# A change to a kernel

A Trainium2 kernel in raw Bass. Each change is traced through the code before it is run; then its result is given, and at the end why.

## The inputs

From the reference program:

~~~python
kernel_name = 'mk_xattn_ffn_d2_seqx_r8_ad4d0c'
~~~

The reference program's inputs, by name, type and shape:

~~~text
x: float32 [2, 512, 128]
ctx_1024: float32 [2, 77, 128]
mask_BxS2_bk0: bool [2, 77]
L0_xattn_Wq: float32 [128, 128]
L0_xattn_Wk: float32 [128, 128]
L0_xattn_Wv: float32 [128, 128]
L0_xattn_Wo: float32 [128, 128]
L0_ffn_W1: float32 [8, 512, 128]
L0_ffn_W2: float32 [8, 128, 512]
L0_ffn_Wr: float32 [8, 128]
L1_xattn_rms_scale: float32 [128]
L1_xattn_q_w: float32 [4, 128, 32]
L1_xattn_kv_w: float32 [2, 1, 128, 32]
L1_xattn_out_w: float32 [4, 32, 128]
L1_ffn_W: float32 [128, 128]
L1_ffn_Wp: float32 [32, 128]
L1_ffn_bp: float32 [32]
L1_ffn_sim: float32 [32, 4]
L1_ffn_temp: float32 [1]
L1_ffn_Wd0: float32 [1, 128]
L1_ffn_Wu0: float32 [128, 1]
L1_ffn_Wd1: float32 [2, 128]
L1_ffn_Wu1: float32 [128, 2]
L1_ffn_Wd2: float32 [4, 128]
L1_ffn_Wu2: float32 [128, 4]
L1_ffn_Wd3: float32 [8, 128]
L1_ffn_Wu3: float32 [128, 8]
~~~

## The kernel

This version passes the check below. Parts that the changes do not touch are left out, as marked.

~~~python
import concourse.bass as bass
from concourse import mybir
from contextlib import ExitStack
P = 128
B, S, D = 2, 512, 128
NT = S // P
TILES = B * NT
KC = 77
KCP = 80
H0, HD0 = 16, 8
GH = 4
G0 = H0 // GH
SETS = H0 // GH
VS = GH * HD0
VM = VS + GH + VS
VW = GH * (VM + HD0)
H1, HD1 = 4, 32
E, F = 8, 512
FC = F // P
E1 = 4
RANKS = [1, 2, 4, 8]
RSUM = sum(RANKS)
PROJ = 32
LAG = 4
NH = 2 * LAG
UE = B * FC
US = 2 * UE
PAIRS = E // 2
NEVER = -(2.0 ** 100)
CLAMP = 4.605170185988091
LAYERS = 4
def columns(*widths):
    out, at = {}, 0
    for name, n in widths:
        out[name] = slice(at, at + n)
        at += n
    return out, at
# ... lines 38 to 43 left out
def fused_layers(nc, x, ctx_nat, ctx_t, mask, c0, w0, c1, w1, moe, out):
# ... lines 45 to 47 left out
    ALU = mybir.AluOpType
    ACT = mybir.ActivationFunctionType
    AX = mybir.AxisListType
    with ExitStack() as ctx:
        def sb(name, shape, dt=fp32):
            return ctx.enter_context(nc.sbuf_tensor(name, shape, dt))
        def sem(name):
            return ctx.enter_context(nc.semaphore(name))
        def sems(name, n=B):
            return [sem(f"{name}{k}") for k in range(n)]
        PS = ctx.enter_context(nc.psum_tensor("PS", [P, 8, 512], fp32))
        C0s = sb("C0s", [P, C0W]); W0s = sb("W0s", [P, W0W])
        C1s = sb("C1s", [P, C1W]); W1s = sb("W1s", [P, W1W])
        ident = C0s[:, C0["ident"]]
        identr = sb("identr", [P, P], f32r)
        X = sb("X", [P, TILES, D])
        Z = sb("Z", [P, TILES, D])
        stats = sb("stats", [P, TILES, 6]); mv = sb("mv", [P, TILES, 2])
        rstd = sb("rstd", [P, TILES]); ve = sb("ve", [P, TILES]); mhalf = sb("mhalf", [P, TILES]); one = sb("one", [P, 1])
        ZT = sb("ZT", [P, B * S])
# ... lines 68 to 70 left out
        negm = sb("negm", [P, B, NT, G0, GH])
        mcat = sb("mcat", [P, B, NT, P], f32r)
        rs = sb("rs", [P, SETS, NT, GH])
        On = sb("On", [P, NT, D])
# ... lines 75 to 77 left out
        PT = shared[0:KC, 2464:5536].rearrange("p (u j n) -> p u j n", u=3, j=2)
        Osb = shared[0:VM, 5536:7584].rearrange("p (s n) -> p s n", s=SETS)
        Vp = sb("Vp", [P, B, SETS, VW], f32r)
        Zhi = sb("Zhi", [P, B * S], f32r); Zlo = sb("Zlo", [P, B * S], f32r)
        Wraw = sb("Wraw", [P, 2, 2, F]); Whi = sb("Whi", [P, 2, 2, F], f32r); Wlo = sb("Wlo", [P, 2, 2, F], f32r)
        Sf = sb("Sf", [P, LAG, S])
        Hhi = Qaug[:, :, :, :].rearrange("p b g n -> p (b g) n")
# ... lines 85 to 118 left out
        stats_ok = sems("stats_ok"); rstd_ok = sems("rstd_ok"); z_ok = sems("z_ok"); zt_ps = sems("zt_ps"); zt_ok = sems("zt_ok"); x_ok = sems("x_ok")
        consts = sem("consts"); idr_ok = sem("idr_ok"); kones = sem("kones"); gsel_ok = sem("gsel_ok")
        k_ps = sem("k_ps"); k_full = sem("k_full"); k_hi = sem("k_hi"); k_ok = sems("k_ok"); v_ps = sem("v_ps"); v_clear = sem("v_clear"); v_hi = sem("v_hi"); v_ok = sem("v_ok")
        q_ps = sem("q_ps"); q_hi = sem("q_hi"); q_ok = sem("q_ok")
        nat_ps = sem("nat_ps"); nat_max = sem("nat_max"); m_cat = sem("m_cat"); m_ps = sem("m_ps"); m_ok = sem("m_ok")
        sc_ps = sem("sc_ps"); exp_ok = sem("exp_ok"); pt_hi = sems("pt_hi"); pt_lo = sems("pt_lo"); pv_ok = sem("pv_ok"); acc_sb = sem("acc_sb")
        on_ps = sem("on_ps"); on_ok = sem("on_ok"); ont_ps = sem("ont_ps"); ont_ok = sem("ont_ok"); proj_ps = sem("proj_ps")
# ... lines 126 to 142 left out
        QBANK = (1, 2, 3, 0)
        QBANK1 = ((3, 2), (5, 4))
        BANKS = ((6, 7, 0, 1), (4, 5, 2, 3))
        def tiles(b):
            return slice(b * NT, (b + 1) * NT)
        def tokens(b):
            return slice(b * S, (b + 1) * S)
        block = ctx.enter_context(nc.Block())
        @block.sync
        def _(sp):
            def part(cols):
                return w0[:, cols]
            sp.dma_start(X[:, tiles(0), :], x_d[:, tiles(0), :]).then_inc(ld_x[0], 16)
            sp.dma_start(W0s[:, W0["q"]], part(W0["q"])).then_inc(ld_wq, 16)
            sp.dma_start(X[:, tiles(1), :], x_d[:, tiles(1), :]).then_inc(ld_x[1], 16)
            sp.dma_start(W0s[:, W0["v"].start:W0["o"].stop], part(slice(W0["v"].start, W0["o"].stop))).then_inc(ld_wvo, 16)
            sp.dma_start(C1s[:, :], c1).then_inc(ld_c1, 16)
            sp.dma_start(W1s[:, :], w1).then_inc(ld_w1, 16)
            sp.dma_start(ctxn[:, :, :], ctx_nat).then_inc(ld_ctxn, 16)
            sp.dma_start(maskw[:, :], mask).then_inc(ld_mask, 16)
            for k in range(2):
                sp.dma_start(Wraw[:, k, :, :], moe[k]).then_inc(ld_moe[k], 16)
            with sp.Fori(1, PAIRS) as i:
                for k in range(2):
                    sp.wait_ge(w_down[k], i)
                    sp.dma_start(Wraw[:, k, :, :], moe[2 * i + k]).then_inc(ld_moe[k], 16)
            for b in range(B):
                sp.wait_ge(x_ok[b], LAYERS)
                sp.dma_start(out_d[:, tiles(b), :], X[:, tiles(b), :]).then_inc(stored, 16)
            sp.wait_ge(stored, 16 * B)
        @block.gpsimd
        def _(pool):
            def link(ins, count=[0]):
                count[0] += 1
                ins.then_inc(pool_step, 1)
                pool.wait_ge(pool_step, count[0])
            def inverse_root(layer, b):
                pool.wait_ge(stats_ok[b], layer + 1)
                nc.gpsimd.tensor_tensor(rstd[:, tiles(b)], ve[:, tiles(b)], mhalf[:, tiles(b)], ALU.pow).then_inc(rstd_ok[b], 1)
                pool.wait_ge(rstd_ok[b], layer + 1)
            def split_weights(i, k, half, ready, n):
                pool.wait_ge(ld_moe[k], 16 * i + 16)
                if ready:
                    pool.wait_ge(*ready)
                hi, lo, raw = Whi[:, k, half, :], Wlo[:, k, half, :], Wraw[:, k, half, :]
                nc.gpsimd.tensor_tensor(hi, raw, one[:, :].broadcast_to([P, F]), ALU.mult).then_inc(w_hi, 1)
                pool.wait_ge(w_hi, 4 * i + n + 1)
                done = (w_up, w_down)[half][k]
                nc.gpsimd.tensor_tensor(lo, raw, hi.bitcast(fp32), ALU.subtract).then_inc(done, 1)
                pool.wait_ge(done, i + 1)
# ... lines 193 to 199 left out
            pool.wait_ge(ld_id, 16)
            nc.gpsimd.tensor_copy(identr[:, :], ident).then_inc(idr_ok, 1)
            pool.wait_ge(idr_ok, 1)
            inverse_root(0, 1)
            nc.gpsimd.memset(mcat[:, :, :, :].bitcast(fp32), 0.0).then_inc(consts, 1)
            pool.wait_ge(consts, 1)
            nc.gpsimd.memset(Hlo[:, :, :].bitcast(fp32), 0.0).then_inc(consts, 1)
            pool.wait_ge(consts, 2)
            nc.gpsimd.memset(more_parts[:, :, :].bitcast(fp32), 0.0).then_inc(consts, 1)
            pool.wait_ge(consts, 3)
            split_weights(0, 0, 0, None, 0)
            split_weights(0, 1, 0, None, 1)
# ... lines 212 to 217 left out
            def probs_low(u):
                pool.wait_ge(pt_hi[0], u + 1)
                nc.gpsimd.tensor_tensor(PTlo[u % 3][0:KC, 0, :], PT[:, u % 3, 0, :], PThi[u % 3][0:KC, 0, :].bitcast(fp32), ALU.subtract).then_inc(pt_lo[0], 1)
                pool.wait_ge(pt_lo[0], u + 1)
# ... lines 222 to 233 left out
            def gate_picker(i, k, ready):
                if ready:
                    pool.wait_ge(*ready)
                nc.gpsimd.tensor_tensor(gsel[:, k, :], C1s[0:2 * E, bass.ds(C1["gsel"].start + (2 * i + k) * P, P)],
                                        one[0:2 * E, :].broadcast_to([2 * E, P]), ALU.mult).then_inc(gsel_ok, 1)
                pool.wait_ge(gsel_ok, 2 * i + k + 1)
# ... lines 240 to 256 left out
            def proj_norms(b):
                pool.wait_ge(pss_ok, b + 1)
                nc.gpsimd.tensor_tensor(rn[:, b, :], ss[:, b, :], mhalf[:, 0:NT], ALU.pow).then_inc(prn_ok, 1)
                pool.wait_ge(prn_ok, b + 1)
# ... lines 261 to 265 left out
        def _(act):
# ... lines 267 to 270 left out
            def copy(to, source):
                return nc.scalar.activation(to, source, ACT.Copy)
            def zt_copy(layer, b, bank):
                act.wait_ge(zt_ps[b], layer + 1)
                copy(ZT[:, tokens(b)], PS[:, bank, :]).then_inc(zt_ok[b], 1)
            def q_high(b, g):
                act.wait_ge(q_ps, G0 * b + g + 1)
                copy(Qaug[0:96, b, g, :], PS[0:96, QBANK[g], :]).then_inc(q_hi, 1)
            def k_high(b):
                act.wait_ge(k_full, b + 1)
                copy(Kaug[0:96, b, :, :], Kf[:, b, :, :, :].rearrange("p g i k -> p g (i k)")).then_inc(k_hi, 1)
            def m_rows(b):
                act.wait_ge(m_ps, b + 1)
                for g in range(G0):
                    copy(Qaug[96:P, b, g, :], PS[32 * g:32 * g + 32, 4, :]).then_inc(m_ok, 1)
# ... lines 286 to 298 left out
            def acc_copy(b, s):
                act.wait_ge(pv_ok, 8 * b + 2 * (s + 1))
                if b:
                    act.wait_ge(on_ps, s + 1)
                copy(Osb[:, s, :], PS[0:VM, 6 + s % 2, :]).then_inc(acc_sb, 1)
            def out_copy(b, bank):
                act.wait_ge(ont_ps, b + 1)
                copy(OnT[:, :], PS[:, bank, :]).then_inc(ont_ok, 1)
            def z_split(b, bank):
                act.wait_ge(zt_ps[b], 2)
                copy(ZT[:, tokens(b)], PS[:, bank, :]).then_inc(zt_ok[b], 1)
                copy(Zhi[:, tokens(b)], PS[:, bank, :]).then_inc(z_hi, 1)
# ... lines 311 to 325 left out
            m_rows(0)
            act.wait_ge(consts, 3)
            for hp in range(8):
                exps(0, hp)
# ... lines 330 to 359 left out
            def half_tanh(b):
                act.wait_ge(margin, b + 1)
                nc.scalar.activation(gw[:, b, 0, :], gw[:, b, 0, :], ACT.Tanh, scale=0.5).then_inc(gw_ok, 1)
            def gate_rows(b):
                act.wait_ge(gt_ps, b + 1)
                copy(gT[:, tokens(b)], PS[0:2 * E, 7 - b, :]).then_inc(gt_ok, 1)
            def gate_copy(i, b):
                act.wait_ge(gate_ps, 4 * i + 2 * b + 1)
                act.wait_ge(y_used, 4 * i + 2 * b + 1)
                copy(Gs[:, 0, :], PS[:, 6, :]).then_inc(gate_sb[0], 1)
            for j in range(LAG):
                if j == 2:
                    half_tanh(0)
                    out_copy(1, 7)
                hidden(0, j, True)
            for j in range(US):
                hidden(j + LAG >= US, (j + LAG) % US, j + LAG < US)
# ... lines 377 to 397 left out
            def q1_high(b):
                act.wait_ge(q1_rot, b + 1)
                copy(Q1hi[:, tokens(b)], Qr[:, b, 0:S]).then_inc(q1_hi, 1)
            def exp1(b, t):
                act.wait_ge(sub1_ok[b], t + 1)
                nc.scalar.activation(Pn1[:, b, t, :], Pn1[:, b, t, :], ACT.Exp, scale=float(HD1) ** -0.5).then_inc(exp1_ok[b], 1)
            def turned_copy(b, t):
                act.wait_ge(tr1_ps[b], t + 1)
                if t >= 2:
                    act.wait_ge(pv1_ok[b], t - 1)
                copy(PT1[:, b, t % 2, :], PS[0:KC, BANKS[b][0], :]).then_inc(pt1_ok[b], 1)
            def out1_copy(b):
                act.wait_ge(ont1_ps, b + 1)
                copy(OnT1[:, b, :], PS[:, BANKS[b][3], :]).then_inc(ont1_ok, 1)
            def low_rank_exp(b):
                act.wait_ge(d_ok, b + 1)
                nc.scalar.activation(ex[:, b, :, :], ex[:, b, :, :], ACT.Exp).then_inc(ex_ok, 1)
            def gated_down_copy(b):
                act.wait_ge(gd_ps, b + 1)
                copy(gdT[:, b, :], PS[0:RSUM, BANKS[b][2], :]).then_inc(gdt_ok, 1)
# ... lines 418 to 446 left out
        def _(dve):
            def link(ins, count=[0]):
                count[0] += 1
                ins.then_inc(dve_step, 1)
                dve.wait_ge(dve_step, count[0])
# ... lines 452 to 462 left out
            def norm_apply(layer, b):
                dve.wait_ge(rstd_ok[b], layer + 1)
                for t in range(b * NT, (b + 1) * NT):
                    last = nc.vector.tensor_scalar(Z[:, t, :], X[:, t, :], mv[:, t, 0:1], rstd[:, t:t + 1],
                                                   ALU.subtract, ALU.mult)
                last.then_inc(z_ok[b], 1)
            def add_to_x(b, bank):
                nc.vector.tensor_tensor(X[:, tiles(b), :], PS[:, bank, :].rearrange("p (t d) -> p t d", d=D),
                                        X[:, tiles(b), :], ALU.add).then_inc(x_ok[b], 1)
            def k_block(b, g):
                dve.wait_ge(k_ps, g // 2 + 1)
                src = PS[0:96, 6 + g // 2, (g % 2) * B * KC + b * KC:(g % 2) * B * KC + (b + 1) * KC]
                ins = nc.vector.tensor_tensor(Kf[:, b, g, :, :], src.unsqueeze(1).broadcast_to([96, GH, KC]),
                                              C0s[0:96, C0["block"]].rearrange("p (i k) -> p i k", i=GH), ALU.mult)
                if g == G0 - 1:
                    ins.then_inc(k_full, 1)
            def k_low():
                dve.wait_ge(k_hi, 1)
                lo = Kaug[64:96, 0, :, :]
                nc.vector.tensor_tensor(lo, Kf[64:96, 0, :, :, :].rearrange("p g i k -> p g (i k)"), lo.bitcast(fp32), ALU.subtract).then_inc(k_ok[0], 1)
            def q_low(b, g):
                dve.wait_ge(q_hi, G0 * b + g + 1)
                lo = Qaug[32:64, b, g, :]
                nc.vector.tensor_tensor(lo, PS[32:64, QBANK[g], :], lo.bitcast(fp32), ALU.subtract).then_inc(q_ok, 1)
            def nat(b, n):
                u = 8 * b + n
                t, gp = n // 2, n % 2
                bank = (4, 6)[n % 2] if b == 0 else 4
                dve.wait_ge(nat_ps, u + 1)
                nc.vector.tensor_reduce(negm[:, b, t, 2 * gp:2 * gp + 2, :],
                                        PS[:, bank:bank + 2, 0:GH * KC].rearrange("p g (i k) -> p g i k", i=GH),
                                        AX.X, ALU.max, negate=True).then_inc(nat_max, 1)
            def max_parts(b):
                dve.wait_ge(nat_max, 8 * (b + 1))
                dve.wait_ge(consts, 1)
                parts = mcat[:, b, :, :].rearrange("p t (g c) -> p t g c", g=G0)
                for part in (0, 1):
                    for t in range(NT):
# ... lines 501 to 520 left out
            def v_low():
                dve.wait_ge(v_hi, B)
                for b in range(B):
                    heads = Vp[0:KC, b, :, :].rearrange("p s (i c) -> p s i c", i=GH)
                    nc.vector.tensor_tensor(heads[:, :, :, VS + GH:VS + GH + HD0], PS[0:KC, 5, b * D:(b + 1) * D].rearrange("p (s i c) -> p s i c", s=SETS, c=HD0),
                                            heads[:, :, :, 0:HD0].bitcast(fp32), ALU.subtract).then_inc(v_ok, 1)
            def probs_parts(u):
                if u == 0:
                    dve.wait_ge(consts, 3)
                dve.wait_ge(exp_ok, u + 1)
                if u >= 3:
# ... lines 532 to 536 left out
            def z_low(b, bank):
                dve.wait_ge(z_hi, b + 1)
                dve.wait_ge(zt_ok[b], 2)
                nc.vector.tensor_tensor(Zlo[:, tokens(b)], PS[:, bank, :], Zhi[:, tokens(b)].bitcast(fp32),
                                        ALU.subtract).then_inc(zsplit_ok, 1)
            def context_norms():
                dve.wait_ge(ld_ctxn, 16)
                link(nc.vector.tensor_tensor(mn[:, :, :], ctxn[:, :, :], ctxn[:, :, :], ALU.mult))
                link(nc.vector.reduce_sum(cstat[:, :], mn[:, :, :], AX.X))
                nc.vector.tensor_scalar(cstat[:, :], cstat[:, :], 1.0 / D, 1e-6, ALU.mult, ALU.add).then_inc(c_ss, 1)
# ... lines 547 to 556 left out
            def mask_rows():
                dve.wait_ge(ld_mask, 16)
                link(nc.vector.tensor_copy(keep[:, :, :], maskw[:, :].bitcast(u8).rearrange("p (b k) -> p b k", b=B)[:, :, 0:KC]))
                link(nc.vector.memset(onesf[:, :], 1.0))
                link(nc.vector.tensor_copy(onesr[:, :], onesf[:, :]))
                nc.vector.tensor_scalar(fill[:, :, :].rearrange("p b (i k) -> p b i k", i=H1), keep[:, :, :].unsqueeze(2).broadcast_to([1, B, H1, KC]),
                                        -1.0, -NEVER, ALU.add, ALU.mult).then_inc(fill_ok, 1)
            def context_rows():
                dve.wait_ge(c_rms, 1)
                for b in range(B):
                    last = nc.vector.tensor_scalar(mn[:, b, :], ctxn[:, b, :], crms[:, b:b + 1], None, ALU.mult)
                last.then_inc(mn_ok, 1)
# ... lines 569 to 576 left out
            def key_blocks():
                dve.wait_ge(kv1_read, 1)
                link(nc.vector.tensor_tensor(Kr[:, 0, :, :], Kr[:, 0, :, :], Kr[:, 1, :, :], ALU.add))
                link(nc.vector.tensor_tensor(Kb[:, :, :, :], Kr[:, 0, :, :].unsqueeze(2).broadcast_to([P, B, H1, KC]),
                                             C1s[:, C1["block"]].rearrange("p (i k) -> p i k", i=H1).unsqueeze(1).broadcast_to([P, B, H1, KC]), ALU.mult))
            def key_parts():
                whole = Kb[:, :, :, :].rearrange("p b i k -> p b (i k)")
                link(nc.vector.tensor_copy(Kbhi[:, :, :], whole))
                nc.vector.tensor_tensor(Kblo[:, :, :], whole, Kbhi[:, :, :].bitcast(fp32), ALU.subtract).then_inc(k1_ok, 1)
            def directions():
                dve.wait_ge(sim_rn, 1)
                dve.wait_ge(t_exp, 1)
                link(nc.vector.tensor_scalar(sims[:, :], sims[:, :], tscale[:, :], None, ALU.mult))
                link(nc.vector.tensor_tensor(simn[:, :, :], W1s[:, W1["sim"]].rearrange("p (e n) -> p e n", e=E1),
                                             sims[:, :].unsqueeze(2).broadcast_to([P, E1, PROJ]), ALU.mult))
# ... lines 592 to 644 left out
            def logits_copy(b, bank):
                dve.wait_ge(lg_ps, b + 1)
                nc.vector.tensor_copy(Lg[:, tiles(b), :], PS[:, bank, 0:NT * E].rearrange("p (t e) -> p t e", e=E)).then_inc(lg_read, 1)
                dve.wait_ge(lg_read, b + 1)
            def choose(b, n):
                def bc(ap):
                    return ap.unsqueeze(2).broadcast_to([P, NT, E])
# ... lines 652 to 657 left out
                link(nc.vector.tensor_tensor(tied, row, bc(top[:, b, n, :]), ALU.is_equal))
                link(nc.vector.tensor_tensor(tied, tied, C1s[:, C1["tie8"]].unsqueeze(1).broadcast_to([P, NT, E]), ALU.mult))
                link(nc.vector.tensor_reduce(tiem[:, tiles(b)], tied, AX.X, ALU.max))
                link(nc.vector.tensor_tensor(pick[:, b, n, :, :], tied, bc(tiem[:, tiles(b)]), ALU.is_equal))
            def weigh(b):
                def bc(ap):
                    return ap.unsqueeze(2).broadcast_to([P, NT, E])
                dve.wait_ge(gw_ok, b + 1)
                nc.vector.tensor_scalar(gw[:, b, 1, :], gw[:, b, 0, :], -0.5, 0.5, ALU.mult, ALU.add)
                link(nc.vector.tensor_scalar(gw[:, b, 0, :], gw[:, b, 0, :], 0.5, 0.5, ALU.mult, ALU.add))
                g = gate[:, tiles(b), :]
                nc.vector.tensor_tensor(g, pick[:, b, 0, :, :], bc(gw[:, b, 0, :]), ALU.mult)
                link(nc.vector.tensor_tensor(tie[:, tiles(b), :], pick[:, b, 1, :, :], bc(gw[:, b, 1, :]), ALU.mult))
                link(nc.vector.tensor_tensor(g, g, tie[:, tiles(b), :], ALU.add))
                link(nc.vector.tensor_copy(gcat[:, tiles(b), 0:E], g))
                nc.vector.tensor_tensor(gcat[:, tiles(b), E:2 * E], g, gcat[:, tiles(b), 0:E].bitcast(fp32), ALU.subtract).then_inc(gcat_ok, 1)
            def hidden_low(i, j):
                dve.wait_ge(h_hi, US * i + j + 1)
                nc.vector.tensor_tensor(Hlo[:, j % NH, :], Sf[:, j % LAG, :], Hhi[:, j % NH, :].bitcast(fp32), ALU.subtract).then_inc(h_ok, 1)
            def gated(i, n):
                b, k = n // 2, n % 2
                if k == 0:
                    dve.wait_ge(gate_sb[0], 2 * i + b + 1)
                else:
                    dve.wait_ge(gate_ps, 4 * i + n + 1)
                    nc.vector.tensor_copy(Gs[:, 1, :], PS[:, 7, :]).then_inc(gate_sb[1], 1)
                    dve.wait_ge(gate_sb[1], 2 * i + b + 1)
                dve.wait_ge(down_ok, US * i + FC * (n + 1))
                nc.vector.tensor_tensor(Yg[:, :], PS[:, 4 + k, :], Gs[:, k, :], ALU.mult).then_inc(y_used, 1)
                dve.wait_ge(y_used, 4 * i + n + 3)
                acc = Yacc[:, tokens(b)]
                nc.vector.tensor_tensor(acc, acc, Yg[:, :], ALU.add).then_inc(y_added, 1)
                dve.wait_ge(y_added, 4 * i + n + 1)
            normalise(1, 0, 4)
            logits_copy(0, 4)
            choose(0, 0)
            normalise(1, 1, 6)
            choose(0, 1)
            hidden_low(0, 0)
            hidden_low(0, 1)
            weigh(0)
            hidden_low(0, 2)
            dve.wait_ge(proj_ps, 2)
            add_to_x(1, 6)
            norm_stats(1, 1)
            hidden_low(0, 3)
            for j in range(US):
                hidden_low(j + LAG >= US, (j + LAG) % US)
                if j == 0:
                    norm_apply(1, 1)
                if j == 3:
                    gated(0, 0)
                    z_low(1, 0)
                    logits_copy(1, 3)
                if j == 5:
                    choose(1, 0)
                if j == 6:
                    choose(1, 1)
                if j == 7:
                    gated(0, 1)
                if j == 10:
                    weigh(1)
                if j == 14:
                    gated(0, 2)
                if j == 15:
                    gated(0, 3)
                    directions()
            with dve.Fori(1, PAIRS - 1) as i:
                for j in range(US):
                    hidden_low(i + (j + LAG) // US, (j + LAG) % US)
                    if j % FC == FC - 1:
                        gated(i, j // FC)
            for j in range(US):
                if j + LAG < US:
                    hidden_low(PAIRS - 1, j + LAG)
                if j % FC == FC - 1:
                    gated(PAIRS - 1, j // FC)
                if j == 9:
                    dve.wait_ge(y_ps, 1)
                    add_to_x(0, BANKS[0][1])
                    norm_stats(2, 0)
                if j == 10:
                    norm_apply(2, 0)
            def rotate(b):
                for n, table in enumerate(("qcos", "qsin")):
                    dve.wait_ge(q1_ps, 2 * b + n + 1)
                    last = nc.vector.tensor_tensor(Qr[:, b, n * S:(n + 1) * S], PS[:, QBANK1[b][n], :], C1s[:, C1[table]], ALU.mult)
                link(last)
                nc.vector.tensor_tensor(Qr[:, b, 0:S], Qr[:, b, 0:S], Qr[:, b, S:2 * S], ALU.add).then_inc(q1_rot, 1)
            def q1_low(b):
                dve.wait_ge(q1_hi, b + 1)
                nc.vector.tensor_tensor(Q1lo[:, tokens(b)], Qr[:, b, 0:S], Q1hi[:, tokens(b)].bitcast(fp32), ALU.subtract).then_inc(q1_ok, 1)
            def subtract_max(b, t):
                dve.wait_ge(nat1_ps[b], t + 1)
                got = PS[:, BANKS[b][2 + t % 2], 0:H1 * KC].rearrange("p (i k) -> p i k", i=H1)
                link(nc.vector.tensor_reduce(mx1[:, b, t, :], got, AX.X, ALU.max))
                nc.vector.tensor_tensor(Pn1[:, b, t, :].rearrange("p (i k) -> p i k", i=H1), got,
                                        mx1[:, b, t, :].unsqueeze(2).broadcast_to([P, H1, KC]), ALU.subtract).then_inc(sub1_ok[b], 1)
            def sums(b, t):
                dve.wait_ge(exp1_ok[b], t + 1)
                return nc.vector.reduce_sum(rs1[:, b, t, :], Pn1[:, b, t, :].rearrange("p (i k) -> p i k", i=H1), AX.X)
            def reciprocals(b):
                link(sums(b, NT - 1))
                link(nc.vector.reciprocal(rs1[:, b, :, :], rs1[:, b, :, :]))
            def normalise1(b):
                dve.wait_ge(pv1_ok[b], NT)
                nc.vector.tensor_tensor(On1[:, b, :, :].rearrange("p t (h d) -> p t h d", d=HD1),
                                        PS[:, BANKS[b][1], :].rearrange("p (t h d) -> p t h d", t=NT, h=H1),
                                        rs1[:, b, :, :].unsqueeze(3).broadcast_to([P, NT, H1, HD1]), ALU.mult).then_inc(on1_ok[b], 1)
            def residual1(b):
                dve.wait_ge(proj1_ps, b + 1)
                add_to_x(b, BANKS[b][1])
            def bc4(ap):
                return ap.unsqueeze(2).broadcast_to([P, NT, E1])
            def project(b):
                dve.wait_ge(pd_ps, b + 1)
                got = PS[:, BANKS[b][3], 0:NT * (PROJ + RSUM)].rearrange("p (t c) -> p t c", t=NT)
                link(nc.vector.tensor_tensor(pj[:, b, :, :], got[:, :, 0:PROJ], W1s[:, W1["bp"]].unsqueeze(1).broadcast_to([P, NT, PROJ]), ALU.add))
                link(nc.vector.tensor_tensor(sq[:, b, :, 0, :], pj[:, b, :, :], pj[:, b, :, :], ALU.mult))
                link(nc.vector.reduce_sum(ss[:, b, :], sq[:, b, :, 0, :], AX.X))
                nc.vector.tensor_scalar_max(ss[:, b, :], ss[:, b, :], 1e-24).then_inc(pss_ok, 1)
                nc.vector.tensor_copy(dn[:, b, :, :], got[:, :, PROJ:PROJ + RSUM])
            def match(b):
                link(nc.vector.tensor_tensor(sq[:, b, :, :, :], pj[:, b, :, :].unsqueeze(2).broadcast_to([P, NT, E1, PROJ]),
                                             simn[:, :, :].unsqueeze(1).broadcast_to([P, NT, E1, PROJ]), ALU.mult))
                link(nc.vector.reduce_sum(lg[:, b, :, :], sq[:, b, :, :, :], AX.X))
            def margins(b):
                dve.wait_ge(prn_ok, b + 1)
                link(nc.vector.tensor_tensor(lg[:, b, :, :], lg[:, b, :, :], bc4(rn[:, b, :]), ALU.mult))
                link(nc.vector.reduce_max(mx[:, b, :], lg[:, b, :, :], AX.X))
                nc.vector.tensor_tensor(ex[:, b, :, :], lg[:, b, :, :], bc4(mx[:, b, :]), ALU.subtract).then_inc(d_ok, 1)
            def choose_one(b):
                link(nc.vector.tensor_tensor(eq[:, b, :, :], lg[:, b, :, :], bc4(mx[:, b, :]), ALU.is_equal))
                link(nc.vector.tensor_tensor(eq[:, b, :, :], eq[:, b, :, :], C1s[:, C1["tie4"]].unsqueeze(1).broadcast_to([P, NT, E1]), ALU.mult))
                link(nc.vector.reduce_max(mx[:, b, :], eq[:, b, :, :], AX.X))
                link(nc.vector.tensor_tensor(eq[:, b, :, :], eq[:, b, :, :], bc4(mx[:, b, :]), ALU.is_equal))
                dve.wait_ge(ex_ok, b + 1)
                link(nc.vector.reduce_sum(lw[:, b, :], ex[:, b, :, :], AX.X))
                link(nc.vector.reciprocal(lw[:, b, :], lw[:, b, :]))
                link(nc.vector.tensor_tensor(eq[:, b, :, :], eq[:, b, :, :], bc4(lw[:, b, :]), ALU.mult))
                c = 0
                for e, r in enumerate(RANKS):
                    part = dn[:, b, :, c:c + r]
                    last = nc.vector.tensor_tensor(part, part, eq[:, b, :, e:e + 1].broadcast_to([P, NT, r]), ALU.mult)
                    c += r
                last.then_inc(gd_ok, 1)
            def finish(b):
                dve.wait_ge(f_ps, b + 1)
                add_to_x(b, BANKS[b][1])
            def second_residual():
                dve.wait_ge(y_ps, 2)
                add_to_x(1, BANKS[1][1])
            rotate(0)
            second_residual()
            q1_low(0)
            norm_stats(2, 1)
            norm_apply(2, 1)
            subtract_max(0, 0)
            subtract_max(0, 1)
            sums(0, 0)
            subtract_max(0, 2)
            sums(0, 1)
            subtract_max(0, 3)
            sums(0, 2)
            reciprocals(0)
            rotate(1)
            q1_low(1)
            normalise1(0)
            subtract_max(1, 0)
            sums(1, 0)
            subtract_max(1, 1)
            residual1(0)
            norm_stats(3, 0)
            subtract_max(1, 2)
            sums(1, 1)
            subtract_max(1, 3)
            norm_apply(3, 0)
            sums(1, 2)
            reciprocals(1)
            normalise1(1)
            project(0)
            residual1(1)
            norm_stats(3, 1)
            match(0)
            margins(0)
            norm_apply(3, 1)
            choose_one(0)
            project(1)
            match(1)
            finish(0)
            margins(1)
            choose_one(1)
            finish(1)
        @block.tensor
        def _(pe):
            def transposes(layer, b, bank):
                pe.wait_ge(z_ok[b], layer + 1)
                for t in range(NT):
                    last = nc.tensor.transpose(PS[:, bank, t * P:(t + 1) * P], Z[:, b * NT + t, :], ident)
                last.then_inc(zt_ps[b], 1)
            def q_proj(b, g):
                pe.wait_ge(zt_ok[b], 1)
                if b:
                    pe.wait_ge(q_ok, g + 1)
                nc.tensor.matmul(PS[0:96, QBANK[g], :], W0s[:, W0["q"]][:, 96 * g:96 * g + 96],
                                 ZT[:, tokens(b)], start=True, stop=True).then_inc(q_ps, 1)
            def nat(b, n):
                t, gp = n // 2, n % 2
                if b == 0:
                    bank = (4, 6)[n % 2]
                    if n < 2:
                        pe.wait_ge(q_ok, 2 * n + 2)
                    if n >= 2:
                        pe.wait_ge(nat_max, n - 1)
                else:
                    bank = 4
                    pe.wait_ge(nat_max, 8 + n)
                for g in (2 * gp, 2 * gp + 1):
                    last = nc.tensor.matmul(PS[:, bank + g % 2, 0:GH * KC], Qaug[0:96, b, g, t * P:(t + 1) * P],
                                            Kaug[0:96, b, g, :], start=True, stop=True)
                last.then_inc(nat_ps, 1)
            def max_rows(b):
                pe.wait_ge(m_cat, b + 1)
                pe.wait_ge(idr_ok, 1)
                for t in range(NT):
                    last = nc.tensor.matmul(PS[:, 4, t * P:(t + 1) * P], mcat[:, b, t, :], identr[:, :], start=True, stop=True)
                last.then_inc(m_ps, 1)
            def scores(b, hp):
                u = 8 * b + hp
                if hp % 2 == 0:
                    pe.wait_ge(m_ok, G0 * b + hp // 2 + 1)
                if u >= 2:
                    pe.wait_ge(exp_ok, u - 1)
                for j in range(2):
                    g, i = (2 * hp + j) // GH, (2 * hp + j) % GH
                    last = nc.tensor.matmul(PS[0:KC, 2 * (u % 2) + j, :], Kaug[:, b, g, i * KC:(i + 1) * KC],
                                            Qaug[:, b, g, :], start=True, stop=True)
                last.then_inc(sc_ps, 1)
            def values(b, hp):
                u, s = 8 * b + hp, hp // 2
                pe.wait_ge(pt_lo[0], u + 1)
                pe.wait_ge(pt_lo[1], u + 1)
                if hp % 2 == 0 and SETS * b + s >= 2:
                    pe.wait_ge(acc_sb, SETS * b + s - 1)
                for j in range(2):
                    i = (2 * hp + j) % GH
                    stationary = Vp[:, b, s, VM * i:VM * (i + 1)]
                    nc.tensor.matmul(PS[0:VM, 6 + s % 2, :], stationary, PThi[u % 3][:, j, :], start=(i == 0), stop=False)
                    last = nc.tensor.matmul(PS[0:VM, 6 + s % 2, :], stationary, PTlo[u % 3][:, j, :], start=False, stop=(i == GH - 1))
                last.then_inc(pv_ok, 1)
            def out_turn(b, s, bank):
                pe.wait_ge(acc_sb, SETS * b + s + 1)
                for t in range(NT):
                    at = 72 * t + (VS + GH) * (s % 2)
                    last = nc.tensor.matmul(PS[:, bank, at:at + VS + GH], Osb[:, s, t * P:(t + 1) * P], C0s[0:VM, C0["fold"]], start=True, stop=True)
                last.then_inc(on_ps, 1)
            def out_back(b, bank):
                pe.wait_ge(on_ok, 2 * b + 2)
                for t in range(NT):
                    last = nc.tensor.transpose(PS[:, bank, t * P:(t + 1) * P], On[:, t, :], ident)
                last.then_inc(ont_ps, 1)
            def out_proj(b, bank):
                pe.wait_ge(ont_ok, b + 1)
                for t in range(NT):
                    last = nc.tensor.matmul(PS[:, bank, t * P:(t + 1) * P], OnT[:, t * P:(t + 1) * P], W0s[:, W0["o"]],
                                            start=True, stop=True)
                last.then_inc(proj_ps, 1)
            def router(b, bank):
                pe.wait_ge(zt_ok[b], 2)
                for t in range(NT):
                    last = nc.tensor.matmul(PS[:, bank, t * E:(t + 1) * E], ZT[:, b * S + t * P:b * S + (t + 1) * P], W1s[:, W1["r"]], start=True, stop=True)
                last.then_inc(lg_ps, 1)
            pe.wait_ge(ld_wk, 16)
            pe.wait_ge(ld_ctx, 16)
            for g in range(G0):
                last = nc.tensor.matmul(PS[0:96, 6 + g // 2, (g % 2) * B * KC:(g % 2 + 1) * B * KC],
                                        W0s[:, W0["k"]][:, 96 * g:96 * g + 96], ctxT[:, :], start=True, stop=True)
                if g % 2:
                    last.then_inc(k_ps, 1)
            pe.wait_ge(ld_id, 16)
            transposes(0, 0, 0)
            pe.wait_ge(ld_wq, 16)
            for g in range(G0):
                q_proj(0, g)
            pe.wait_ge(ld_wvo, 16)
            for b in range(B):
                last = nc.tensor.matmul(PS[0:KC, 5, b * D:(b + 1) * D], ctxT[:, b * KC:(b + 1) * KC], W0s[:, W0["v"]],
                                        start=True, stop=True)
            last.then_inc(v_ps, 1)
            transposes(0, 1, 4)
            pe.wait_ge(k_ok[0], 1)
            pe.wait_ge(zt_ok[1], 1)
            pe.wait_ge(v_ok, B)
            for n in range(8):
                if n == 1:
                    pe.wait_ge(k_full, 2)
                nat(0, n)
                if n % 2:
                    q_proj(1, n // 2)
            max_rows(0)
            pe.wait_ge(q_ok, 2 * G0)
            pe.wait_ge(kones, 1)
            pe.wait_ge(k_ok[1], 1)
            for hp in range(8):
                scores(0, hp)
                if hp == 0:
                    pe.wait_ge(m_ok, G0)
                nat(1, hp)
                if hp >= 3:
                    values(0, hp - 3)
            values(0, 5)
            values(0, 6)
            max_rows(1)
            out_turn(0, 0, 5)
            out_turn(0, 1, 5)
            values(0, 7)
            for hp in range(8):
                scores(1, hp)
                if hp >= 3:
                    values(1, hp - 3)
                if hp == 1:
                    pe.wait_ge(on_ok, 1)
                    out_turn(0, 2, 5)
                    out_turn(0, 3, 5)
                if hp == 2:
                    out_back(0, 5)
                if hp == 0:
                    pe.wait_ge(m_ok, 2 * G0)
                    pe.wait_ge(mn_ok, 1)
                    for b in range(B):
                        last = nc.tensor.transpose(PS[:, 4, b * KC:(b + 1) * KC], mn[:, b, :], ident[0:KC, 0:KC])
                    last.then_inc(mn_ps, 1)
                if hp == 1:
                    pe.wait_ge(w1s_ok, 1)
                    pe.wait_ge(mnt_ok, 1)
                    for n, name in enumerate(("k", "krot")):
                        nc.tensor.matmul(PS[:, 4, n * B * KC:(n + 1) * B * KC], W1s[:, W1[name]], mnT[:, :, :].rearrange("p b k -> p (b k)"), start=True, stop=True)
                    at = 2 * B * KC
                    for b in range(B):
                        last = nc.tensor.matmul(PS[0:KC, 4, at + b * HD1:at + (b + 1) * HD1], mnT[:, b, :], W1s[:, W1["v"]], start=True, stop=True)
                    last.then_inc(kv1_ps, 1)
                if hp == 3:
                    pe.wait_ge(kv1_read, 1)
                    out_proj(0, 4)
                if hp == 6:
                    transposes(1, 0, 5)
                if hp == 7:
                    out_turn(1, 0, 4)
            values(1, 5)
            values(1, 6)
            out_turn(1, 1, 4)
            values(1, 7)
            pe.wait_ge(on_ok, 3)
            router(0, 4)
            def gate_rows(b):
                pe.wait_ge(gcat_ok, b + 1)
                for t in range(NT):
                    last = nc.tensor.matmul(PS[0:2 * E, 7 - b, t * P:(t + 1) * P], gcat[:, b * NT + t, :], identr[:, :], start=True, stop=True)
                last.then_inc(gt_ps, 1)
            def gate_spread(i, n):
                b, k = n // 2, n % 2
                if b == 0:
                    pe.wait_ge(gsel_ok, 2 * i + k + 1)
                nc.tensor.matmul(PS[:, 6 + k, :], gsel[:, k, :], gT[:, tokens(b)], start=True, stop=True).then_inc(gate_ps, 1)
            def three(to, half, k, c, right_hi, right_lo, start, stop):
                hi, lo = Whi[:, k, half, c * P:(c + 1) * P], Wlo[:, k, half, c * P:(c + 1) * P]
                nc.tensor.matmul(to, hi, right_hi, start=start, stop=False)
                nc.tensor.matmul(to, lo, right_hi, start=False, stop=False)
                return nc.tensor.matmul(to, hi, right_lo, start=False, stop=stop)
            def up(i, j, first=False):
                b, k, c = j // (2 * FC), j // FC % 2, j % FC
                if b == 0 and c == 0:
                    pe.wait_ge(w_up[k], i + 1)
                if not first:
                    pe.wait_ge(silu_ok, US * i + j - LAG + 1)
                three(PS[:, j % LAG, :], 0, k, c, Zhi[:, tokens(b)], Zlo[:, tokens(b)], True, True).then_inc(h_ps, 1)
            def down(i, j):
                b, k, c = j // (2 * FC), j // FC % 2, j % FC
                if b == 0 and c == 0:
                    pe.wait_ge(w_down[k], i + 1)
                pe.wait_ge(h_ok, US * i + j + 1)
                if c == 0:
                    pe.wait_ge(y_used, 4 * i + j // FC + 1)
                three(PS[:, 4 + k, :], 1, k, c, Hhi[:, j % NH, :], Hlo[:, j % NH, :], c == 0, c == FC - 1).then_inc(down_ok, 1)
            pe.wait_ge(zsplit_ok, 1)
            pe.wait_ge(exp_ok, 16)
            up(0, 0, True)
            out_turn(1, 2, 6)
            out_turn(1, 3, 6)
            up(0, 1, True)
            up(0, 2, True)
            up(0, 3, True)
            out_back(1, 7)
            pe.wait_ge(lg_read, 1)
            down(0, 0)
            out_proj(1, 6)
            for j in range(US):
                if j:
                    down(0, j)
                if j == 7:
                    pe.wait_ge(silu_ok, 2 * FC)
                    router(1, 3)
                    pe.wait_ge(zsplit_ok, 2)
                    for n in range(2 * FC, 2 * FC + LAG):
                        if n % LAG == 3:
                            pe.wait_ge(lg_read, 2)
                        up(0, n)
                elif not LAG <= j < 2 * FC:
                    up(j + LAG >= US, (j + LAG) % US)
                if j == 2:
                    gate_rows(0)
                if j == 4:
                    pe.wait_ge(gt_ok, 1)
                    pe.wait_ge(x_ok[1], 1)
                    gate_spread(0, 0)
                if j == 5:
                    pe.wait_ge(silu_ok, LAG + 1)
                    transposes(1, 1, 0)
                if j == 6:
                    gate_spread(0, 1)
                if j == 13:
                    gate_rows(1)
                if j == 14:
                    pe.wait_ge(gt_ok, 2)
                    gate_spread(0, 2)
                if j == 15:
                    gate_spread(0, 3)
            with pe.Fori(1, PAIRS - 1) as i:
                for j in range(US):
                    down(i, j)
                    up(i + (j + LAG) // US, (j + LAG) % US)
                    if j % FC == 1:
                        gate_spread(i, j // FC)
            def y_back(b, bank):
                pe.wait_ge(y_added, 4 * PAIRS - 2 * (1 - b))
                for t in range(NT):
                    last = nc.tensor.transpose(PS[:, bank, t * P:(t + 1) * P], Yacc[:, b * S + t * P:b * S + (t + 1) * P], ident)
                last.then_inc(y_ps, 1)
            for j in range(US):
                down(PAIRS - 1, j)
                if j + LAG < US:
                    up(PAIRS - 1, j + LAG)
                if j % FC == 1 and j < 13:
                    gate_spread(PAIRS - 1, j // FC)
                if j == 10:
                    y_back(0, BANKS[0][1])
                if j == 13:
                    pe.wait_ge(x_ok[0], 2)
                    gate_spread(PAIRS - 1, 3)
                if j == 14:
                    pe.wait_ge(silu_ok, PAIRS * US - FC + 1)
                    transposes(2, 0, 0)
            def q1_proj(b, n):
                pe.wait_ge(zt_ok[b], 3)
                pe.wait_ge(x_ok[b], 2)
                nc.tensor.matmul(PS[:, QBANK1[b][n], :], W1s[:, W1[("q", "qrot")[n]]], ZT[:, tokens(b)], start=True, stop=True).then_inc(q1_ps, 1)
            def nat1(b, t):
                if t == 0:
                    pe.wait_ge(q1_ok, b + 1)
                    pe.wait_ge(fill_ok, 1)
                    pe.wait_ge(k1_ok, 1)
                    if b:
                        pe.wait_ge(q1_rot, 1)
                if t >= 2:
                    pe.wait_ge(sub1_ok[b], t - 1)
                to = PS[:, BANKS[b][2 + t % 2], 0:H1 * KC]
                at = slice(b * S + t * P, b * S + (t + 1) * P)
                nc.tensor.matmul(to, Q1hi[:, at], Kbhi[:, b, :], start=True, stop=False)
                nc.tensor.matmul(to, Q1hi[:, at], Kblo[:, b, :], start=False, stop=False)
                nc.tensor.matmul(to, Q1lo[:, at], Kbhi[:, b, :], start=False, stop=False)
                nc.tensor.matmul(to, onesr[:, :], fill[:, b, :], start=False, stop=True).then_inc(nat1_ps[b], 1)
            def turn(b, t):
                pe.wait_ge(exp1_ok[b], t + 1)
                if t:
                    pe.wait_ge(pt1_ok[b], t)
                elif b == 0:
                    pe.wait_ge(y_used, 4 * PAIRS + 2)
                for h in range(H1):
                    last = nc.tensor.transpose(PS[0:KC, BANKS[b][0], h * P:(h + 1) * P], Pn1[:, b, t, h * KC:(h + 1) * KC], ident)
                last.then_inc(tr1_ps[b], 1)
            def values1(b, t):
                pe.wait_ge(pt1_ok[b], t + 1)
                for h in range(H1):
                    at = t * P + h * HD1
                    last = nc.tensor.matmul(PS[:, BANKS[b][1], at:at + HD1], PT1[:, b, t % 2, h * P:(h + 1) * P],
                                            V1[:, b, :], start=True, stop=True)
                last.then_inc(pv1_ok[b], 1)
            def out1_back(b):
                pe.wait_ge(on1_ok[b], 1)
                for t in range(NT):
                    last = nc.tensor.transpose(PS[:, BANKS[b][3], t * P:(t + 1) * P], On1[:, b, t, :], ident)
                last.then_inc(ont1_ps, 1)
            def out1_proj(b):
                pe.wait_ge(ont1_ok, b + 1)
                for t in range(NT):
                    last = nc.tensor.matmul(PS[:, BANKS[b][1], t * P:(t + 1) * P], OnT1[:, b, t * P:(t + 1) * P], W1s[:, W1["o"]], start=True, stop=True)
                last.then_inc(proj1_ps, 1)
            def projections(b):
                pe.wait_ge(zt_ok[b], 4)
                w = PROJ + RSUM
                for t in range(NT):
                    last = nc.tensor.matmul(PS[:, BANKS[b][3], t * w:(t + 1) * w], ZT[:, b * S + t * P:b * S + (t + 1) * P], W1s[:, W1["pd"]], start=True, stop=True)
                last.then_inc(pd_ps, 1)
            def gated_down_rows(b):
                pe.wait_ge(gd_ok, b + 1)
                for t in range(NT):
                    last = nc.tensor.transpose(PS[0:RSUM, BANKS[b][2], t * P:(t + 1) * P], dn[:, b, t, :], ident)
                last.then_inc(gd_ps, 1)
            def base_product(b):
                pe.wait_ge(x_ok[b], 3)
                for t in range(NT):
                    nc.tensor.matmul(PS[:, BANKS[b][1], t * P:(t + 1) * P], ZT[:, b * S + t * P:b * S + (t + 1) * P], W1s[:, W1["base"]], start=(t == 0), stop=False)
            def last_product(b):
                pe.wait_ge(gdt_ok, b + 1)
                for t in range(NT):
                    last = nc.tensor.matmul(PS[:, BANKS[b][1], t * P:(t + 1) * P], gdT[:, b, t * P:(t + 1) * P], W1s[0:RSUM, W1["up"]], start=False, stop=(t == NT - 1))
                last.then_inc(f_ps, 1)
            pe.wait_ge(silu_ok, PAIRS * US)
            q1_proj(0, 0)
            q1_proj(0, 1)
            y_back(1, BANKS[1][1])
            nat1(0, 0)
            nat1(0, 1)
            transposes(2, 1, BANKS[1][0])
            nat1(0, 2)
            turn(0, 0)
            nat1(0, 3)
            q1_proj(1, 0)
            turn(0, 1)
            values1(0, 0)
            q1_proj(1, 1)
            turn(0, 2)
            values1(0, 1)
            turn(0, 3)
            values1(0, 2)
            values1(0, 3)
            nat1(1, 0)
            out1_back(0)
            nat1(1, 1)
            out1_proj(0)
            turn(1, 0)
            nat1(1, 2)
            turn(1, 1)
            values1(1, 0)
            nat1(1, 3)
            turn(1, 2)
            values1(1, 1)
            transposes(3, 0, BANKS[0][0])
            turn(1, 3)
            values1(1, 2)
            values1(1, 3)
            out1_back(1)
            projections(0)
            out1_proj(1)
            base_product(0)
            transposes(3, 1, BANKS[1][0])
            gated_down_rows(0)
            projections(1)
            last_product(0)
            base_product(1)
            gated_down_rows(1)
            last_product(1)
def kernel(**inputs):
    import numpy as np
    import concourse.bacc as bacc
    from concourse.bass_utils import run_bass_kernel_spmd as run
    a = {k: np.asarray(v) for k, v in inputs.items()}
    f4 = np.float32
    def pack(cols, width, **parts):
        out = np.zeros((P, width), f4)
        for name, (row, part) in parts.items():
            out[row:row + part.shape[0], cols[name]] = part
        return out
    row = np.arange(P)
    def block_mask(rows, per, heads):
        m = np.zeros((rows, heads, KC), f4)
        m[np.arange(rows), (np.arange(rows) // per) % heads, :] = 1
        return m.reshape(rows, -1)
    ones = np.zeros((32, GH, KC), f4)
    for i in range(GH):
        ones[i, i] = 1
        ones[GH + i, i] = 1
    fold = np.concatenate([np.eye(VS + GH, dtype=f4), np.eye(VS, VS + GH, dtype=f4)])
    c0 = pack(C0, C0W, ident=(0, np.eye(P, dtype=f4)), block=(0, block_mask(96, HD0, GH)),
              ones=(96, ones.reshape(32, -1)), fold=(0, fold))
    half = HD1 // 2
    timescale = np.power(f4(10000.0), f4(2.0 / HD1) * np.arange(half, dtype=f4)).astype(f4)
    def rope(pos):
        rad = pos.astype(f4)[None, :] / timescale[:, None]
        sin, cos = np.sin(rad), np.cos(rad)
        return np.tile(np.concatenate([cos, cos]), (H1, 1)), np.tile(np.concatenate([-sin, sin]), (H1, 1))
    qcos, qsin = rope(np.arange(KC, KC + S))
    kcos, ksin = rope(np.arange(KC))
    gsel = np.zeros((2 * E, E, P), f4)
    for e in range(E):
        gsel[e, e] = 1
        gsel[E + e, e] = 1
    c1 = pack(C1, C1W, qcos=(0, qcos), qsin=(0, qsin), kcos=(0, kcos), ksin=(0, ksin), block=(0, block_mask(P, HD1, H1)),
              gsel=(0, gsel.reshape(2 * E, -1)),
              tie8=(0, np.tile(np.arange(E, 0, -1, dtype=f4), (P, 1))), tie4=(0, np.tile(np.arange(E1, 0, -1, dtype=f4), (P, 1))))
    def thrice(w):
        w = w.T.reshape(D, G0, 1, GH * HD0)
        return np.broadcast_to(w, (D, G0, 3, GH * HD0)).reshape(D, -1)
    w0 = pack(W0, W0W, k=(0, thrice(a["L0_xattn_Wk"])), q=(0, thrice(a["L0_xattn_Wq"])),
              v=(0, a["L0_xattn_Wv"].T), o=(0, a["L0_xattn_Wo"].T))
    qw = a["L1_xattn_q_w"].transpose(1, 0, 2)
    swap = np.r_[half:HD1, 0:half]
    kw = a["L1_xattn_kv_w"][0, 0]
    downs = np.concatenate([a[f"L1_ffn_Wd{i}"] for i in range(E1)], 0).T
    ups = np.concatenate([a[f"L1_ffn_Wu{i}"] for i in range(E1)], 1).T
    w1 = pack(W1, W1W, r=(0, a["L0_ffn_Wr"].T), q=(0, qw.reshape(D, -1)), qrot=(0, qw[:, :, swap].reshape(D, -1)),
              k=(0, np.tile(kw, (1, H1))), krot=(0, np.tile(kw[:, swap], (1, H1))), v=(0, a["L1_xattn_kv_w"][1, 0]),
              o=(0, a["L1_xattn_out_w"].reshape(D, D)), rms=(0, a["L1_xattn_rms_scale"][:, None]),
              pd=(0, np.concatenate([a["L1_ffn_Wp"].T, downs], 1)), base=(0, a["L1_ffn_W"].T), up=(0, ups),
              bp=(0, np.tile(a["L1_ffn_bp"], (P, 1))), sim=(0, np.tile(a["L1_ffn_sim"].T.reshape(1, -1), (P, 1))),
              temp=(0, np.tile(a["L1_ffn_temp"], (P, 1))))
    up = a["L0_ffn_W1"].transpose(0, 2, 1)
    down = a["L0_ffn_W2"].reshape(E, D, FC, P).transpose(0, 3, 2, 1).reshape(E, P, FC * D)
    mask = np.zeros((B, KCP), np.bool_)
    mask[:, :KC] = a["mask_BxS2_bk0"]
    arrays = {
        "x": a["x"], "ctx_nat": a["ctx_1024"].transpose(1, 0, 2), "ctx_t": a["ctx_1024"].transpose(2, 0, 1).reshape(D, B * KC),
        "mask": mask.view(np.uint32).reshape(1, -1),
        "c0": c0, "w0": w0, "c1": c1, "w1": w1, "moe": np.concatenate([up, down], 2),
    }
    arrays = {k: np.ascontiguousarray(v) for k, v in arrays.items()}
    nc = bacc.Bacc("TRN2", target_bir_lowering=False, num_devices=1)
    args = [nc.dram_tensor(n, v.shape, mybir.dt.from_np(v.dtype), kind="ExternalInput").ap() for n, v in arrays.items()]
    args.append(nc.dram_tensor("out", (B, S, D), mybir.dt.float32, kind="ExternalOutput").ap())
    fused_layers(nc, *args)
    return run(nc, [arrays], core_ids=[0]).results[0]["out"]
~~~

## The check

Each version is built for the chip and then run in the instruction-level simulator with its race detector on. The run must end, and the outputs must be finite and agree with the reference within bounds. A version can fail by a data race, a semaphore race, a deadlock, NaN or inf, wrong values, a read of memory that it has not written, or a refusal by the build. The simulator fills memory that was never written with NaN and refuses most reads of bytes that still belong to an earlier tile.

## Change 1, to the kernel above

~~~diff
--- before.py
+++ after.py
@@ -850,6 +850,9 @@
             finish(1)
         @block.tensor
         def _(pe):
+            def keep_clock(n, bank, moving):
+                for _ in range(n):
+                    nc.tensor.matmul(PS[:, bank, :], identr[:, :], moving, start=True, stop=True)
             def transposes(layer, b, bank):
                 pe.wait_ge(z_ok[b], layer + 1)
                 for t in range(NT):
@@ -954,7 +957,12 @@
                 nat(0, n)
                 if n % 2:
                     q_proj(1, n // 2)
+            pe.wait_ge(nat_max, 7)
+            pe.wait_ge(consts, 1)
+            pe.wait_ge(idr_ok, 1)
+            keep_clock(6, 5, mcat[:, 1, :, :])
             max_rows(0)
+            keep_clock(3, 5, mcat[:, 1, :, :])
             pe.wait_ge(q_ok, 2 * G0)
             pe.wait_ge(kones, 1)
             pe.wait_ge(k_ok[1], 1)
@@ -1176,6 +1184,7 @@
             q1_proj(0, 0)
             q1_proj(0, 1)
             y_back(1, BANKS[1][1])
+            keep_clock(16, 1, Whi[:, 0, 0, :])
             nat1(0, 0)
             nat1(0, 1)
             transposes(2, 1, BANKS[1][0])
@@ -1191,31 +1200,43 @@
             turn(0, 3)
             values1(0, 2)
             values1(0, 3)
+            keep_clock(3, 0, Whi[:, 0, 0, :])
             nat1(1, 0)
             out1_back(0)
             nat1(1, 1)
+            keep_clock(2, 0, Whi[:, 0, 0, :])
             out1_proj(0)
             turn(1, 0)
             nat1(1, 2)
+            keep_clock(2, 0, Whi[:, 0, 0, :])
             turn(1, 1)
             values1(1, 0)
             nat1(1, 3)
+            keep_clock(2, 0, Whi[:, 0, 0, :])
             turn(1, 2)
             values1(1, 1)
             transposes(3, 0, BANKS[0][0])
+            keep_clock(2, 0, Whi[:, 0, 0, :])
             turn(1, 3)
             values1(1, 2)
             values1(1, 3)
+            keep_clock(3, 0, Whi[:, 0, 0, :])
             out1_back(1)
             projections(0)
+            keep_clock(2, 0, Whi[:, 0, 0, :])
             out1_proj(1)
             base_product(0)
+            keep_clock(12, 0, Whi[:, 0, 0, :])
             transposes(3, 1, BANKS[1][0])
+            keep_clock(4, 0, Whi[:, 0, 0, :])
             gated_down_rows(0)
+            keep_clock(3, 6, Whi[:, 0, 0, :])
             projections(1)
             last_product(0)
             base_product(1)
+            keep_clock(14, 6, Whi[:, 0, 0, :])
             gated_down_rows(1)
+            keep_clock(4, 6, Whi[:, 0, 0, :])
             last_product(1)
 def kernel(**inputs):
     import numpy as np
~~~

### Trace

1. The diff, hunk by hunk.
 - `keep_clock(n, bank, moving)` is defined: n matmuls of stationary `identr` [128,128] against `moving`, writing all of `PS[:, bank, :]`, `start=True, stop=True`, with no increment.
 - After the `nat(0, n)` loop: waits `nat_max>=7`, `consts>=1`, `idr_ok>=1`, then 6 matmuls into bank 5 from `mcat[:, 1, :, :]`. After `max_rows(0)`: 3 more into bank 5.
 - After `y_back(1, ...)`: 16 into bank 1 from `Whi[:, 0, 0, :]`.
 - From `values1(0, 3)` to just before `gated_down_rows(0)`: groups of 3, 2, 2, 2, 2, 3, 2, 12 and 4 into bank 0.
 - After `gated_down_rows(0)`: groups of 3, 14 and 4 into bank 6.

2. Operand legality. `identr` is f32r and `mcat` is f32r, as is `Whi`. The output is 512 fp32 columns, exactly one 2 KiB bank, which the Trainium skill's PSUM page gives as the matmul limit. `Whi[:, 0, 0, :]` has F = 512 columns. `mcat[:, 1, :, :]` is [128, 4, 128], contiguous, 512 elements per partition, against a [128, 512] output. Does the three-dimensional moving operand matter? Element counts agree, 4*128 = 512, and an engine operand is an access pattern of step/count pairs, so the hardware form is legal. Whether the builder compares dimension by dimension is not printed; a small doubt stays. The printed code flattens `mnT` before its matmul, although a flat view is not shown to be required.

3. First data of the new reads. `identr` is written by the Pool copy with `idr_ok`, and PE now waits `idr_ok>=1`. All of `mcat` is zeroed by `nc.gpsimd.memset(mcat[:, :, :, :].bitcast(fp32), 0.0).then_inc(consts, 1)`, the first `consts` increment; Pool waits after each, so `consts>=1` means that memset. The half `b = 1` is therefore written before the read, and the values are zero.

4. Does any engine write `mcat[:, 1]` while these matmuls read it? `max_parts` is partly left out. Its printed head waits `nat_max >= 8*(b+1)`, which is 16 for b = 1. Value 16 needs `nat_ps` = 16, from `nat(1, 7)`. PE issues that long after both `keep_clock` calls. The Trainium skill's TensorE page says matmuls start and complete in program order, so the reads are over. `max_parts(0)` takes `mcat[:, b, :, :]` with b = 0, disjoint bytes. Closed.

5. Bank 5 at the first group. Earlier use: V products, read for `v_hi` and by `v_low`; PE waited `v_ok>=B` before `nat(0, 0)`. Then `nat(0, n)`: even n write banks 4 and 5, odd n banks 6 and 7. First trip n = 0 uses 4, 5; n = 1 uses 6, 7; n = 6 uses 4, 5; n = 7 uses 6, 7. The DVE reduce of n = 6 reads `PS[:, 4:6]` and raises `nat_max` from 6 to 7. Does 7 cover n = 6? The reduces are on one FIFO queue, each with one increment, so the seventh is n = 6. The n = 7 reduce may still run, on banks 6 and 7. Bank 5 has no reader left.

6. Bank 5 at the second group. After `max_rows(0)`, ACT reads bank 4 in `m_rows(0)`; another bank does not collide. `q_proj(1, ...)` uses banks 1, 2, 3, 0 and `q_high`/`q_low` read those. The next writer of bank 5 is `nat(1, 0)`, with `start=True`, on PE after `keep_clock`; queue order holds and its `nat_ps` comes after. DVE reads bank 5 only after `nat_ps>=9`. Closed.

7. Can the added waits deadlock? `nat_max>=7` needs `nat_ps` up to 7, already issued by PE. The conditions on DVE are those that `nat(0, 7)` and later `max_rows(0)` need anyway: `max_rows(0)` waits `m_cat>=1`, which follows `nat_max>=8` and `consts>=1`. So all three waits are weaker than or equal to what follows. No cycle.

8. Bank 1 with 16 matmuls. Its last user was `up(3, j)` for j%4 == 1, read by ACT. `hidden` is partly left out, but PE waits `silu_ok >= PAIRS*US` = 4*16 = 64 before `q1_proj(0, 0)`, the same semaphore on which `up` reuses the bank. Banks of neighbours: `q1_proj(0, *)` 3 and 2, `y_back(1)` 5, `transposes(2, 0, 0)` 0. None is bank 1. The next writer is `nat1(0, 1)`, bank `BANKS[0][3]` = 1, `start=True` first, later in PE order. DVE reads it only after `nat1_ps[0]>=2`. Closed.

9. `Whi[:, 0, 0, :]` reads. Its printed writer is `split_weights(i, 0, 0, ...)`, Pool, last i = 3. `up(3, 0)` waits `w_up[0]>=4`, and that increment follows the `w_hi` wait on the high part. PE therefore holds the order. Could a later buffer share those bytes? `Whi` is its own `sb` allocation; the views in lines 85 to 118 are not printed, and `weights_second` is partly left out. No printed line writes `Whi` after i = 3. This is residual risk only.

10. Bank 0 at `keep_clock(3, 0)` after `values1(0, 3)`. Writers of bank 0: `transposes(2, 0, 0)`, `nat1(0, 0)`, `nat1(0, 2)`. Readers: the layer 2 ZT copy (`q1_proj` waited `zt_ok[0]>=3`), `subtract_max(0, 0)` and `subtract_max(0, 2)`, all of whose reads precede `sub1_ok[0]` = 3. Does PE know this? `turn(0, 2)` waits `exp1_ok[0]>=3`; `exp1` waits `sub1_ok[0]>=t+1`, so 3 is reached. `turn(0, 3)` extends it to 4. Bank 0 is idle.

11. Bank 0 in the later groups. `nat1(1, t)` uses banks 2 and 3, `turn(1, *)` 4, `values1(1, *)` and `out1_proj(1)` 5, `out1_back(0)` and `projections(0)` 1, `out1_proj(0)` and `base_product(0)` 7, `transposes(3, 0)` 6, `transposes(3, 1)` 4, `out1_back(1)` 3. None reads or writes 0. The last group of 4 precedes `gated_down_rows(0)`, which writes bank 0; ACT's `gated_down_copy(0)` reads after `gd_ps>=1`. No bank 0 group stands after that transpose, since the diff switches to bank 6 there.

12. Bank 6 at `keep_clock(3, 6)`. Last use: `transposes(3, 0, 6)`, copied by ACT into ZT with `zt_ok[0]` = 4. `projections(0)` waits `zt_ok[0]>=4`, earlier in PE order. Earlier `turn(0, *)` contents in bank 6 were copied by `turned_copy`, which `values1(0, 3)` awaited with `pt1_ok[0]>=4`. After it: `projections(1)` bank 3, `last_product(0)` 7, `base_product(1)` 5, `gated_down_rows(1)` 2, `last_product(1)` 5. Bank 6 has no further use.

13. Open accumulation groups. `base_product(0)` leaves bank 7 open until `last_product(0)`, and `base_product(1)` leaves bank 5 open. `first_mm` clears bits over the output's bank only, per the Trainium skill's PSUM page. The `keep_clock` groups in between target 0 and 6, so bits of 7 and 5 survive. The 16-matmul group sits after a finished `y_back`, and `nat1` groups are closed when issued.

14. Weighing. Every new write finds its bank released by a wait PE has already passed, no counter changes, and results of the filler are never read. The riskiest access is bank 5 against the DVE reduce of `nat(0, 6)`, closed by `pe.wait_ge(nat_max, 7)`; next is bank 0 after `values1(0, 3)`, closed by `turn`'s `exp1_ok` wait. Remaining doubt is the builder's view of the `mcat` shape and unseen views over `Whi`. The forecast is a pass.

Verdict before the run: it passes the check (chance of passing: 85 in 100).

### Result

The version passed the check.

## Why change 1 passed

A near version failed with a data race:

~~~text
RaceCondition: Single-core race (core 0)
READ(mcat) without proper synchronization with prior op WRITE(mcat) which is Pool instruction #16, but this READ is only synchronized with Pool instructions through #15.
Prior Instruction I-111 :  PL Memset wait:S[rstd_ok1]>=1 out=[dt.float32@mcat_set:[[1024, 128], [1, 1024]]] mode=Const constant=0  update:S[consts]++1
Current Instruction I-1879 :  PE Matmult wait:S[nat_max]>=7 out=[dt.float32@PS_set+2560:[[4096, 128], [1, 512]]] in=[dt.float32r@mcat_set+512:[[1024, 128], [1, 512]], dt.float32r@identr_set:[[128, 128], [1, 128]]] start_tensor_calc=True stop_tensor_calc=True tile_size=(128, 128) tile_position=(0, 0) 
~~~

From that version to this one:

~~~diff
--- before.py
+++ after.py
@@ -959,4 +959,6 @@
                     q_proj(1, n // 2)
             pe.wait_ge(nat_max, 7)
+            pe.wait_ge(consts, 1)
+            pe.wait_ge(idr_ok, 1)
             keep_clock(6, 5, mcat[:, 1, :, :])
             max_rows(0)
~~~

The weakest place is the new read of `mcat[:, 1, :, :]`. In the passing kernel PE first touched `mcat` in `max_rows`, behind `pe.wait_ge(m_cat, b + 1)`, and the DVE work before that passes `dve.wait_ge(consts, 1)` in `max_parts`. The filler runs before `max_rows(0)`. Its `pe.wait_ge(nat_max, 7)` frees bank 5 from the reduce of `nat(0, 6)`, but the `nat_max` chain says nothing of the Pool memset.

The near version kept only that wait. The message names the pair: I-111, Pool Memset of `mcat` with `S[consts]++1`, against I-1879, PE Matmult waiting `nat_max>=7` and reading `mcat`. PE was ordered only through Pool instruction #15; the memset is #16.

The deciding rule, from the message and the code, is that the reader needs a semaphore path from the writer of those bytes. `pe.wait_ge(consts, 1)` gives it: the memset makes the first increment, and Pool waits for 1 straight after. `identr` is also covered by that line, because Pool passes `pool.wait_ge(idr_ok, 1)` before the memset; the `idr_ok` wait alone would leave the reported pair open (not run).

The later fillers read `Whi`, guarded by `w_up[0]`, and use banks 1 and 0 between their users and bank 6 after its last one.

On a chip. No chip run of this version is shown, and a pass in the simulator leaves that open.

The trace in hindsight. The forecast was right. Step 3 decided it, tying `consts>=1` to the memset of all of `mcat`; step 4 closed the later write. No step's conclusion proves false here, but two descriptions do not match the printed code: step 8 calls `hidden` partly left out, and step 9 says the same of `weights_second`, while no definition of `hidden` is printed and the name `weights_second` does not appear in it at all. Step 14 ranked bank 5 as the riskiest access, while the near run broke on `mcat`, which step 3 had already closed. The doubt of step 2 about the three-dimensional operand is settled: the message prints that read as `[1, 512]`, and the version built. The pass also settles, for the simulator, the unseen views over `Whi` in step 9. Step 8 rested partly on `hidden`, of which only calls are printed, and step 4 on `max_parts`, which is partly left out.

To carry over. When filler matmuls are placed ahead of an existing consumer, check each operand they read for a wait on its own writer, since the wait that frees the PSUM bank need not order the memset of the operand.
